# A change to a kernel

A Trainium2 kernel in raw Bass. Each change is traced through the code before it is run; then its result is given, and at the end why.

## The inputs

The reference program's inputs, by name, type and shape:

~~~text
L0_attn_X: float32 [2, 1024, 256]
L0_attn_ln_g: float32 [256]
L0_attn_ln_b: float32 [256]
L0_attn_Wq: float32 [256, 256]
L0_attn_bq: float32 [256]
L0_attn_Wk: float32 [256, 256]
L0_attn_bk: float32 [256]
L0_attn_Wv: float32 [256, 256]
L0_attn_bv: float32 [256]
L0_attn_Wo: float32 [256, 256]
L0_attn_bo: float32 [256]
L0_ffn_U: float32 [8, 256, 64]
L0_ffn_V: float32 [8, 64, 256]
L0_ffn_W1: float32 [256, 256]
L0_ffn_b1: float32 [256]
L0_ffn_W2: float32 [256, 8]
L0_ffn_b2: float32 [8]
~~~

## The kernel

This version passes the check below. Parts that the changes do not touch are left out, as marked.

~~~python
from contextlib import ExitStack
import concourse.bass as bass
from concourse import mybir
ALU = mybir.AluOpType
ACT = mybir.ActivationFunctionType
AX = mybir.AxisListType
F32 = mybir.dt.float32
F32R = mybir.dt.float32r
BF16 = mybir.dt.bfloat16
I32 = mybir.dt.int32
P = 128
HEADS = 16
DH = 16
HPG = 4
VW = 32
CHUNK = 512
TPC = CHUNK // P
LN_EPS = 1e-5
MASKED = -1e30
RSQRT_MAGIC = float(0x5F3759DF)
DVE_RING, ACT_RING = 4, 3
STACKS = 3
PROBS = 3
ROWS = 2 * 3 * DH
def max_units(tiles):
    units = []
    for t in range(tiles):
        for k0 in range(0, (t + 1) * P, CHUNK):
            w = min(CHUNK, (t + 1) * P - k0)
            n = 4 if w == P else 2 if w == 2 * P else 1
            units += [(t, k0, w, tuple(range(j, j + n)), k0 + w == (t + 1) * P) for j in range(0, HPG, n)]
    return units
def score_steps(tiles):
    return [(c, kt, max(kt * P, c * CHUNK), kt == TPC * (c + 1) - 1)
            for c in range(tiles // TPC) for kt in range(TPC * (c + 1))]
# ... lines 36 to 41 left out
    at = [(g, s) for g, c in blocks for s, step in enumerate(steps) if step[0] == c]
# ... lines 43 to 46 left out
    order, issued, due = [], 0, []
# ... lines 48 to 61 left out
    def target(k):
        for (k0, n0), (k1, n1) in zip(course, course[1:]):
            if k < k1:
                return n0 + (n1 - n0) * (k - k0) / (k1 - k0)
        return len(todo)
    issue_max(course[0][1])
    opening, order = order, []
# ... lines 69 to 83 left out
        if 0 < k <= len(at):
            order.append(("value", b, *at[k - 1]))
            g, s = at[k - 1]
            if s == len(steps) - 1 and g + STACKS < groups:
                order += [("stack", b, g + STACKS, c) for c in range(chunks)]
    return opening, order
def woven(*lists):
    at = sorted(((i + 0.5) / len(l), n, i) for n, l in enumerate(lists) for i in range(len(l)))
    return [lists[n][i] for _, n, i in at]
def program_order(batches, groups, tiles, parts):
    C = tiles // TPC
    ks, pairs = range(parts), range(0, tiles, 2)
    def chunk_tiles(c):
        return range(c * TPC, (c + 1) * TPC)
    def begin(b, c):
        return ([("xt", b, c, k) for k in ks] + [("qk", b, m, c, w) for m in ks for w in range(2)]
                + [("stack", b, 0, c)])
    def residual(b, c):
        return [("ot", b, c, k) for k in ks] + [
            ("r1", b, t) for t in pairs if t in chunk_tiles(c)] + [("ln2", b, c * TPC, TPC)]
    def mixture(b, c):
        return ([("x1t", b, c, k) for k in ks], [("h", b, c, k) for k in ks] + [("lg", b, c), ("weigh", b, c)])
    def maps(b, c):
        ts = chunk_tiles(c)
        o = [[("vx", b, t)] * (t in ts) + [("avt", b, t - 1)] * (t - 1 in ts) + [("u", b, t - 2)] * (t - 2 in ts)
             for t in range(ts[0], ts[-1] + 3)]
        return [e for part in o for e in part]
    half = len(pairs) // 2
    vs = [[("v", b, t) for t in pairs] for b in range(batches)]
    third = [[("ln3", b, c * TPC, TPC) for c in range(C)] for b in range(batches)]
    order = ([("load", 0)] + [("ln1", 0, c * TPC, TPC) for c in range(C)] + [("bo", 0)] + begin(0, 0) + begin(0, 1)[:parts])
    for b in range(batches):
        nb = b + 1
        res = [residual(b, c) for c in range(C)]
        mix = [mixture(b, c) for c in range(C)]
        m = [maps(b, c) for c in range(C)]
        beside = {35: res[0][:parts], 36: res[0][parts:parts + 1], 37: res[0][parts + 1:], 41: mix[0][0], 42: mix[0][1][:parts], 43: mix[0][1][parts:], 44: [("alpha", b, 0)] + m[0][:1], 45: m[0][1:2],
                  46: m[0][2:4], 47: m[0][4:6], 48: m[0][6:7], 49: m[0][7:8], 50: m[0][8:9]}
        if nb < batches:
            beside[30] = [("early", nb)]
            beside[38] = [("ln1", nb, 0, TPC)]
            beside[43] += [("ln1", nb, TPC, TPC)]
        if b == 0:
            beside[0], beside[1] = vs[0][1:3], vs[0][3:]
        opening, rest = attention_order(b, groups, tiles, beside)
        stacks = [("stack", b, g, c) for g in range(1, STACKS) for c in range(C)]
        qks = begin(b, 1)[parts:]
        if b == 0:
            order += qks + woven(opening, vs[0][:1]) + stacks
        else:
            order += qks[:3] + woven(qks[3:-1], before[:5], opening[:5]) + qks[-1:]
            order += woven(before[5:], opening[5:], vs[b][:1]) + third[b - 1][1:] + vs[b][1:] + stacks
        order += rest
        turned, mixed = mix[1]
        ot, (r4, r6, n) = res[1][:parts], res[1][parts:]
        if nb < batches:
            first, second = begin(nb, 0), begin(nb, 1)
            before = m[1]
            order += ot + first[:parts] + [r4, r6, n] + first[parts:parts + 2] + m[0][9:]
            order += [("load", nb), ("bo", nb)] + turned + first[parts + 2:parts + 3] + mixed[:parts] + first[parts + 3:]
            order += mixed[parts:] + second[:parts] + [("alpha", b, 1)] + third[b][:1]
        else:
            order += ot + [r4, r6, n] + m[0][9:] + turned + mixed
            order += [("alpha", b, 1)] + m[1][:2] + third[b][:1] + m[1][2:-3] + [("ln3", b, TPC, 2)] + m[1][-3:] + [("ln3", b, TPC + 2, 2)]
    return order
def block_kernel(nc, x, vecs, rows, wq, wk, wv, wo, w1, w2, vt, ut, out):
    NB, S, D = x.shape
    T = S // P
    C = S // CHUNK
    KC = D // P
    E = w2.shape[1]
    ER = vt.shape[1]
    RC = ER // P
    G = HEADS // HPG
    PAIRS = HPG // 2
    units, steps = max_units(T), score_steps(T)
    U, ST = len(units), len(steps)
    order = program_order(NB, G, T, KC)
    x_v = x.rearrange("b (t p) d -> b p t d", p=P)
    out_v = out.rearrange("b (t p) d -> b p t d", p=P)
    with ExitStack() as ctx:
        def sb(name, shape, dt=F32):
            return ctx.enter_context(nc.sbuf_tensor(name, shape, dt))
        def sem(name):
            return ctx.enter_context(nc.semaphore(name))
# ... lines 169 to 175 left out
        cols = sb("cols", [P, 5, KC])
        flat = sb("flat", [P, 2 * D + E])
        ident = sb("ident", [P, P])
        ident_b = sb("ident_b", [P, P], BF16)
        mask = sb("mask", [P, P], BF16)
        x_in = sb("x_in", [P, T, D])
        x1 = sb("x1", [P, T, D])
        qk = sb("qk", [P, 2, 2, C, KC, CHUNK])
        va = sb("va", [P, T, HEADS, VW])
        stq = [sb(f"stq{i}", [P, C, HPG, CHUNK], F32R) for i in range(STACKS)]
        stk = [sb(f"stk{i}", [P, C, PAIRS, CHUNK], F32R) for i in range(STACKS)]
        pr = [sb(f"pr{i}", [P, HPG, CHUNK]) for i in range(PROBS)]
        mx = sb("mx", [P, 2, C, C, HPG, TPC])
        mhl = sb("mhl", [P, 2, 2, HPG, TPC], F32R)
        mrow = sb("mrow", [2 * HPG * TPC, 2, P], F32R)
        av_raw = sb("av_raw", [P, 2, CHUNK])
        rs = sb("rs", [P, TPC, HPG])
        st6 = sb("st6", [P, T, 6])
        mv = sb("mv", [P, T, 2])
        nv = sb("nv", [P, 4, TPC])
        rstd = sb("rstd", [P, T])
# ... lines 197 to 199 left out
        alpha = sb("alpha", [P, C, TPC, E])
        o_t = h_t = sb("o_t", [P, KC, CHUNK])
        x1_t = sb("x1_t", [P, KC, CHUNK])
        avx = sb("avx", [P, 2, ER])
        avt = sb("avt", [P, 2, ER])
        o_sb = y = x1
        early_x, early_xh = ([qk[:, w, w, c].rearrange("p m (t d) -> p (m t) d", d=D) for c in range(C)] for w in range(2))
        xt = pr[2][:].rearrange("p (c k) s -> p c k s", c=C)
        ps = ctx.enter_context(nc.psum_tensor("ps", [P, 8, CHUNK], F32))
        values_bank = ps[:, DVE_RING + ACT_RING, :]
        s_cols = sem("s_cols")
        s_flat = sem("s_flat")
        s_w = {n: sem(f"s_w_{n}") for n in ("qk", "v", "o", "1", "2", "vt", "ut")}
        s_early = sem("s_early")
        s_x = [sem(f"s_x{i}") for i in range(T // 2)]
        s_ident = sem("s_ident")
        s_mask = sem("s_mask")
        s_stack_init = sem("s_stack_init")
        s_minus = sem("s_minus")
        s_ones = sem("s_ones")
        s_bo = sem("s_bo")
        s_dve = sem("s_dve")
        s_xh = sem("s_xh")
        s_act_full = sem("s_act_full")
        s_act_free = sem("s_act_free")
        s_dve_full = sem("s_dve_full")
        s_dve_free = sem("s_dve_free")
        s_high = sem("s_high")
        s_stack = [[sem(f"s_stack{i}_{c}") for c in range(C)] for i in range(STACKS)]
        s_split = sem("s_split")
        s_rows = [sem(f"s_rows{i}") for i in range(2)]
        s_causal = sem("s_causal")
        s_value = sem("s_value")
        s_drain = sem("s_drain")
        s_x1 = sem("s_x1_done")
        s_logits = sem("s_logits")
        s_weighed = sem("s_weighed")
        s_y = sem("s_y")
        s_out = sem("s_out")
        def count(*kinds):
            return {ev: n + 1 for n, ev in enumerate(e for e in order if e[0] in kinds)}
        n_act = count("xt", "score", "ot", "x1t", "h", "avt")
        n_dve = count("qk", "v", "max", "rows", "turn", "r1", "lg", "vx", "u")
        n_high = count("qk")
        n_ln1, n_ln2, n_ln3, n_weigh = count("ln1"), count("ln2"), count("ln3"), count("weigh")
        n_logits = count("lg")
        n_split, n_rows = count("split"), count("rows")
        n_value, n_drain = count("value"), count("drain")
        on_diagonal = [s for s, (c, kt, q0, _) in enumerate(steps) if q0 == kt * P]
        n_causal = {ev: n + 1 for n, ev in enumerate(e for e in order if e[0] == "value" and e[3] in on_diagonal)}
        LOADS = 16 * 6
        def act_bank(ev):
            return ps[:, DVE_RING + (n_act[ev] - 1) % ACT_RING, :]
        def dve_bank(ev):
            return ps[:, (n_dve[ev] - 1) % DVE_RING, :]
        def probs(b, g, s):
            return pr[(n_value["value", b, g, s] - 1) % PROBS]
        def xh(b, c):
            return early_xh[c] if b else pr[0][:, 2 * c:2 * c + 2].rearrange("p h (t d) -> p (h t) d", d=D)
        def stored(b):
            return sum(ev[1] < b for ev in n_ln3)
        def stack_of(b, g):
            return (b * G + g) % STACKS
        def last_step(c):
            return [s for s in range(ST) if steps[s][0] == c][-1]
        def span(c):
            return slice(c * CHUNK, (c + 1) * CHUNK)
        def tile(t):
            return slice(t * P, (t + 1) * P)
        block = ctx.enter_context(nc.Block())
        @block.sync
        def _(sp):
            def weight(dst, src, name):
                sp.dma_start(dst, src.rearrange("(k p) n -> p k n", p=P)).then_inc(s_w[name], 16)
            for ev in order:
                kind, b = ev[:2]
                if kind == "load":
                    for i in range(T // 2):
                        if b and i == 0:
                            sp.wait_ge(s_x1, n_ln2["ln2", b - 1, (C - 1) * TPC, TPC])
                        sp.dma_start(x_in[:, 2 * i:2 * i + 2, :], x_v[b, :, 2 * i:2 * i + 2, :]).then_inc(s_x[i], 16)
                        if b == 0 and i == 1:
                            sp.dma_start(cols[:], vecs.rearrange("p (v k) -> p v k", v=5)).then_inc(s_cols, 16)
                            weight(w_qk[:, :, 0, :], wq, "qk")
                            weight(w_qk[:, :, 1, :], wk, "qk")
                    if b == 0:
                        sp.dma_start(flat[:], rows.partition_broadcast(P)).then_inc(s_flat, 16)
                        weight(w_v[:], wv, "v")
                if kind == "early":
                    for c in range(C):
                        sp.wait_ge(s_stack[stack_of(b - 1, G - 1)][c], LOADS * ((b * G - 1) // STACKS + 1))
                    for c in range(C):
                        sp.dma_start(early_x[c], x_v[b, :, c * TPC:(c + 1) * TPC, :]).then_inc(s_early, 16)
                if kind == "stack":
                    _, _, g, c = ev
                    sp.wait_ge(s_dve_free, n_dve["qk", b, KC - 1, c, 1])
                    n = b * G + g
                    if n < STACKS:
                        sp.wait_ge(s_stack_init, n + 1)
                    else:
                        sp.wait_ge(s_value, n_value["value", *divmod(n - STACKS, G), ST - 1])
                    q, k = stq[stack_of(b, g)], stk[stack_of(b, g)]
                    two, one = slice(0, ROWS * 2 // 3), slice(ROWS * 2 // 3, ROWS)
                    heads = slice(2 * g * DH, 2 * (g + 1) * DH)
                    loads = [(k[two, c], qk[heads, 1, :, c]), (k[one, c], qk[heads, 1, 0, c])]
                    for i in range(2):
                        head = slice((2 * g + i) * DH, (2 * g + i + 1) * DH)
                        high = qk[head, 0, 0, c].rearrange("p m s -> p (m s)").unsqueeze(1)
                        loads += [(q[2 * i * DH:2 * (i + 1) * DH, c, 2 * i:2 * i + 2], high.to_broadcast([DH, 2, KC * CHUNK])),
                                  (q[one.start + i * DH:one.start + (i + 1) * DH, c, 2 * i:2 * i + 2], qk[head, 0, 1, c])]
                    for dst, src in loads:
                        sp.dma_start(dst.bitcast(F32), src).then_inc(s_stack[stack_of(b, g)][c], 16)
                    if n == 0 and c == C - 1:
                        weight(w_o[:], wo, "o")
                        weight(w_1[:], w1, "1")
                        weight(w_2[:], w2, "2")
                        weight(v_t[:], vt, "vt")
                        weight(u_t[:], ut, "ut")
                if kind == "rows":
                    _, _, g, c = ev
                    sp.wait_ge(s_dve_free, n_dve[ev])
                    sp.dma_start(stq[stack_of(b, g)][ROWS:ROWS + 2, c].bitcast(F32),
                                 mrow[:, c, :].bitcast(F32)).then_inc(s_rows[c], 16)
                if kind == "ln3":
                    _, _, t, n = ev
                    sp.wait_ge(s_y, n_ln3[ev])
                    sp.dma_start(out_v[b, :, t:t + n, :], y[:, t:t + n, :]).then_inc(s_out, 16)
            sp.wait_ge(s_out, 16 * stored(NB))
        @block.gpsimd
        def _(pool):
            pool.memset(ident[:], 0.0).then_inc(s_ident, 1)
            pool.memset(stq[0][0:ROWS].bitcast(F32), 0.0).then_inc(s_stack_init, 1)
            pool.wait_ge(s_ident, 1)
            pool.affine_select(out=ident[:], in_=ident[:], compare_op=ALU.not_equal, fill=1.0, base=0,
                               pattern=[[-1, P]], channel_multiplier=1).then_inc(s_ident, 1)
            pool.memset(ident_b[:], 0.0).then_inc(s_mask, 1)
            pool.memset(mask[:], 0.0).then_inc(s_mask, 1)
            pool.wait_ge(s_mask, 2)
            pool.affine_select(out=ident_b[:], in_=ident_b[:], compare_op=ALU.not_equal, fill=1.0, base=0,
                               pattern=[[-1, P]], channel_multiplier=1).then_inc(s_mask, 1)
            pool.affine_select(out=mask[:], in_=mask[:], compare_op=ALU.is_ge, fill=MASKED, base=0,
                               pattern=[[-1, P]], channel_multiplier=1).then_inc(s_mask, 1)
            pool.memset(va[:, :, :, DH:], 1.0).then_inc(s_ones, 1)
            for i in range(1, STACKS):
                pool.memset(stq[i][0:ROWS].bitcast(F32), 0.0).then_inc(s_stack_init, 1)
            pool.wait_ge(s_stack_init, STACKS)
            for i in range(STACKS):
                pool.memset(stk[i][ROWS:ROWS + 2].bitcast(F32), -1.0).then_inc(s_minus, 1)
                pool.wait_ge(s_minus, i + 1)
            for ev in order:
                kind, b = ev[:2]
                if kind == "bo":
                    pool.wait_ge(s_flat, 16)
                    for t in range(T):
                        if t % 2 == 0:
                            pool.wait_ge(s_x[t // 2], 16 * (b + 1))
                        if b == 0 and t % TPC == 0:
                            pool.wait_ge(s_xh, t // TPC + 1)
                        pool.tensor_tensor(x_in[:, t, :], x_in[:, t, :], flat[:, D:2 * D], ALU.add).then_inc(s_bo, 1)
                if kind == "value" and ev in n_causal:
                    _, _, g, s = ev
                    q0 = steps[s][2]
                    blk = probs(b, g, s)[:, :, q0 % CHUNK:q0 % CHUNK + P]
                    pool.wait_ge(s_act_free, n_act["score", b, g, s, HPG - 1])
                    pool.affine_select(out=blk, in_=blk, compare_op=ALU.is_ge, fill=0.0, base=0,
                                       pattern=[[0, HPG], [1, P]], channel_multiplier=-1).then_inc(s_causal, 1)
        @block.scalar
        def _(act):
            act.wait_ge(s_cols, 16)
            nc.scalar.activation(le[:, 0, 0, 0:1], cols[:, 0, 0:1], ACT.Exp)
            for ev in order:
                kind, b = ev[:2]
                if kind in ("xt", "ot", "x1t", "h"):
                    _, _, c, k = ev
                    act.wait_ge(s_act_full, n_act[ev])
                    if kind == "xt":
                        ins = nc.scalar.activation(xt[:, c, k, :], act_bank(ev), ACT.Identity,
                                                   scale=cols[:, 0, k:k + 1], bias=cols[:, 1, k:k + 1])
                    elif kind == "h":
                        ins = nc.scalar.activation(h_t[:, k, :], act_bank(ev), ACT.Relu, bias=cols[:, 4, k:k + 1])
                    else:
                        ins = nc.scalar.activation((o_t if kind == "ot" else x1_t)[:, k, :], act_bank(ev), ACT.Copy)
                    ins.then_inc(s_act_free, 1)
                if kind == "qk":
                    _, _, m, c, w = ev
                    act.wait_ge(s_dve_full, n_dve[ev])
                    nc.scalar.activation(qk[:, w, 0, c, m].bitcast(F32R), dve_bank(ev),
                                         ACT.Identity, bias=cols[:, 2 + w, m:m + 1]).then_inc(s_high, 1)
                if kind == "score":
                    _, _, g, s, j = ev
                    c, kt, q0, _ = steps[s]
                    n = n_value["value", b, g, s]
                    if j == 0 and n > PROBS:
                        act.wait_ge(s_value, n - PROBS)
                    act.wait_ge(s_act_full, n_act[ev])
                    nc.scalar.activation(probs(b, g, s)[:, j, q0 - c * CHUNK:], act_bank(ev)[:, q0 - c * CHUNK:],
                                         ACT.Exp, scale=DH ** -0.5).then_inc(s_act_free, 1)
                if kind == "drain":
                    _, _, g, c = ev
                    act.wait_ge(s_value, n_value["value", b, g, last_step(c)])
                    n = n_drain[ev]
                    if n > 2:
                        before = [e for e in order if e[0] == "drain"][n - 3]
                        act.wait_ge(s_dve_full, n_dve["turn", *before[1:]])
                    nc.scalar.activation(av_raw[:, n % 2, :], values_bank, ACT.Copy).then_inc(s_drain, 1)
                if kind == "weigh":
                    c = ev[2]
                    act.wait_ge(s_logits, n_logits["lg", b, c])
                    nc.scalar.activation(le[:, c], lg[:, c], ACT.Exp).then_inc(s_weighed, 1)
                if kind == "avt":
                    t = ev[2]
                    act.wait_ge(s_act_full, n_act[ev])
                    if t >= 2:
                        act.wait_ge(s_dve_full, n_dve["u", b, t - 2])
                    nc.scalar.activation(avt[:, t % 2, :], act_bank(ev), ACT.Copy).then_inc(s_act_free, 1)
        @block.vector
        def _(dve):
            done = [0]
            def link(ins):
                done[0] += 1
                ins.then_inc(s_dve, 1)
                dve.wait_ge(s_dve, done[0])
            def make_rstd(ts):
                v, i, yy, t = (nv[:, n, :len(ts)] for n in range(4))
                span_ = slice(ts[0], ts[-1] + 1)
                link(nc.vector.tensor_scalar(v, mv[:, span_, 1], LN_EPS, None, ALU.add))
                link(nc.vector.tensor_scalar(i.bitcast(I32), v.bitcast(I32), 1, None, ALU.logical_shift_right))
                link(nc.vector.tensor_scalar(yy.bitcast(I32), i.bitcast(I32), -1.0, RSQRT_MAGIC, ALU.mult, ALU.add))
                for step in range(3):
                    link(nc.vector.tensor_tensor(t, yy, yy, ALU.mult))
                    link(nc.vector.scalar_tensor_tensor(i, t, -0.5, v, ALU.mult, ALU.mult))
                    dst = rstd[:, span_] if step == 2 else yy
                    link(nc.vector.scalar_tensor_tensor(dst, i, 1.5, yy, ALU.add, ALU.mult))
            def layer_norm(ts, dst, src, sem_):
                for t in ts:
                    ins = nc.vector.bn_stats(st6[:, t, :], src[:, t - ts[0], :])
                link(ins)
                for t in ts:
                    ins = nc.vector.bn_aggr(mv[:, t, :], st6[:, t, :])
                link(ins)
                make_rstd(ts)
                for t in ts:
                    ins = nc.vector.tensor_scalar(dst[:, t - ts[0], :], src[:, t - ts[0], :], mv[:, t, 0:1], rstd[:, t:t + 1],
                                                  ALU.subtract, ALU.mult)
                ins.then_inc(sem_, 1)
            for ev in order:
                kind, b = ev[:2]
                if kind == "ln1":
                    _, _, t, n = ev
                    if b == 0:
                        for i in range(t // 2, (t + n) // 2):
                            dve.wait_ge(s_x[i], 16)
                    else:
                        dve.wait_ge(s_early, 16 * C * b)
                    c = t // TPC
                    layer_norm(range(t, t + n), xh(b, c), early_x[c] if b else x_in[:, t:t + n], s_xh)
                if kind == "qk":
                    _, _, m, c, w = ev
                    if n_high[ev] == 1:
                        dve.wait_ge(s_cols, 16)
                        dve.wait_ge(s_flat, 16)
                    dve.wait_ge(s_high, n_high[ev])
                    nc.vector.scalar_tensor_tensor(
                        qk[:, w, 1, c, m].bitcast(F32R), dve_bank(ev), cols[:, 2 + w, m:m + 1],
                        qk[:, w, 0, c, m], ALU.add, ALU.subtract).then_inc(s_dve_free, 1)
                if kind == "v":
                    t = ev[2]
                    dve.wait_ge(s_dve_full, n_dve[ev])
                    nc.vector.tensor_tensor(
                        va[:, t:t + 2, :, 0:DH],
                        dve_bank(ev).rearrange("p (t h d) -> p t h d", t=2, h=HEADS),
                        flat[:, 0:D].rearrange("p (h d) -> p h d", h=HEADS).unsqueeze(1).to_broadcast([P, 2, HEADS, DH]),
                        ALU.add).then_inc(s_dve_free, 1)
                if kind == "max":
                    _, _, g, u = ev
                    t, k0, w, heads, _ = units[u]
                    dve.wait_ge(s_dve_full, n_dve[ev])
                    if t % TPC == 0 and k0 == 0 and heads[0] == 0 and b * G + g >= 2:
                        dve.wait_ge(s_split, n_split["split", *divmod(b * G + g - 2, G), t // TPC])
                    dst = mx[:, g % 2, t // TPC, k0 // CHUNK, heads[0]:heads[-1] + 1, t % TPC]
                    src = dve_bank(ev)[:, 0:len(heads) * w].rearrange("p (h k) -> p h k", k=w)
                    nc.vector.tensor_reduce(dst, src, AX.X, ALU.max).then_inc(s_dve_free, 1)
                    last_max = n_dve[ev]
                if kind == "split":
                    _, _, g, c = ev
                    dve.wait_ge(s_dve_free, last_max)
                    whole = mx[:, g % 2, c, 0]
                    if c:
                        link(nc.vector.tensor_tensor(whole, mx[:, g % 2, c, 0], mx[:, g % 2, c, 1], ALU.max))
                    if b * G + g:
                        dve.wait_ge(s_dve_full, n_dve["rows", *divmod(b * G + g - 1, G), c])
                    link(nc.vector.tensor_copy(mhl[:, c, 0], whole))
                    nc.vector.tensor_tensor(mhl[:, c, 1], whole, mhl[:, c, 0].bitcast(F32),
                                            ALU.subtract).then_inc(s_split, 1)
                if kind == "rows":
                    _, _, g, c = ev
                    dve.wait_ge(s_dve_full, n_dve[ev])
                    if b * G + g:
                        dve.wait_ge(s_rows[c], 16 * (b * G + g))
                    nc.vector.tensor_copy(mrow[:, c, :], dve_bank(ev)[0:2 * HPG * TPC, 0:P]).then_inc(s_dve_free, 1)
                if kind == "turn":
                    _, _, g, c = ev
                    dve.wait_ge(s_dve_full, n_dve[ev])
                    if b and g == 0 and c == 0:
                        dve.wait_ge(s_out, 16 * stored(b))
                    o4 = dve_bank(ev).rearrange("p (t h v) -> p t h v", t=TPC, h=HPG)
                    link(nc.vector.reciprocal(rs[:], o4[:, :, :, DH]))
                    nc.vector.tensor_tensor(
                        o_sb[:, c * TPC:(c + 1) * TPC, g * HPG * DH:(g + 1) * HPG * DH].rearrange(
                            "p t (h d) -> p t h d", h=HPG),
                        o4[:, :, :, 0:DH], rs[:].unsqueeze(3).to_broadcast([P, TPC, HPG, DH]),
                        ALU.mult).then_inc(s_dve_free, 1)
                if kind == "r1":
                    t = ev[2]
                    dve.wait_ge(s_dve_full, n_dve[ev])
                    dve.wait_ge(s_bo, b * T + t + 2)
                    nc.vector.tensor_tensor(x_in[:, t:t + 2, :], dve_bank(ev).rearrange("p (t d) -> p t d", t=2),
                                            x_in[:, t:t + 2, :], ALU.add).then_inc(s_dve_free, 1)
                    dve.wait_ge(s_dve_free, n_dve[ev])
                if kind == "ln2":
                    layer_norm(range(ev[2], ev[2] + ev[3]), x1[:, ev[2]:ev[2] + ev[3]], x_in[:, ev[2]:ev[2] + ev[3]], s_x1)
                if kind == "lg":
                    c = ev[2]
                    dve.wait_ge(s_dve_full, n_dve[ev])
                    b2 = flat[:, 2 * D:].unsqueeze(1).to_broadcast([P, TPC, E])
                    nc.vector.tensor_tensor(lg[:, c], dve_bank(ev)[:, 0:TPC * E].rearrange("p (t e) -> p t e", t=TPC), b2,
                                            ALU.add).then_inc(s_dve_free, 1)
                    dve.wait_ge(s_dve_free, n_dve[ev])
                    link(nc.vector.tensor_reduce(sm[:, c], lg[:, c], AX.X, ALU.max))
                    nc.vector.tensor_tensor(lg[:, c], lg[:, c], sm[:, c].unsqueeze(2).to_broadcast([P, TPC, E]),
                                            ALU.subtract).then_inc(s_logits, 1)
                if kind == "alpha":
                    c = ev[2]
                    dve.wait_ge(s_weighed, n_weigh["weigh", b, c])
                    link(nc.vector.tensor_reduce(sm[:, c], le[:, c], AX.X, ALU.add))
                    link(nc.vector.reciprocal(sm[:, c], sm[:, c]))
                    link(nc.vector.tensor_tensor(alpha[:, c], le[:, c], sm[:, c].unsqueeze(2).to_broadcast([P, TPC, E]),
                                                 ALU.mult))
                if kind == "vx":
                    t = ev[2]
                    dve.wait_ge(s_dve_full, n_dve[ev])
                    if t >= 2:
                        dve.wait_ge(s_act_full, n_act["avt", b, t - 2])
                    nc.vector.tensor_tensor(
                        avx[:, t % 2, :].rearrange("p (e r) -> p e r", e=E),
                        dve_bank(ev).rearrange("p (e r) -> p e r", e=E),
                        alpha[:, t // TPC, t % TPC, :].unsqueeze(2).to_broadcast([P, E, ER // E]),
                        ALU.mult).then_inc(s_dve_free, 1)
                if kind == "u":
                    t = ev[2]
# ... lines 550 to 555 left out
        def _(pe):
            def take_act(ev):
                if n_act[ev] > ACT_RING:
                    pe.wait_ge(s_act_free, n_act[ev] - ACT_RING)
                return act_bank(ev)
            def take_dve(ev):
                if n_dve[ev] > DVE_RING:
                    pe.wait_ge(s_dve_free, n_dve[ev] - DVE_RING)
                return dve_bank(ev)
            def weights(name, b, n=16):
                if b == 0:
                    pe.wait_ge(s_w[name], n)
            def turn(bank, src, k):
                for i in range(TPC):
                    last = nc.tensor.transpose(bank[:, tile(i)], src[:, i, tile(k)], ident[:])
                return last
            def product(out_, lhs, rhs, n):
                for k in range(n):
                    last = nc.tensor.matmul(out_, lhs(k), rhs(k), start=(k == 0), stop=(k == n - 1))
                return last
            pe.wait_ge(s_ident, 2)
            for ev in order:
                kind, b = ev[:2]
                if kind in ("xt", "ot", "x1t"):
# ... lines 580 to 584 left out
                    if kind == "ot":
                        pe.wait_ge(s_dve_free, n_dve["turn", b, G - 1, c])
                        src = o_sb[:, c * TPC:(c + 1) * TPC]
                    if kind == "x1t":
                        pe.wait_ge(s_x1, n_ln2["ln2", b, c * TPC, TPC])
                        src = x1[:, c * TPC:(c + 1) * TPC]
                    turn(bank, src, k).then_inc(s_act_full, 1)
                if kind == "qk":
                    _, _, m, c, w = ev
                    bank = take_dve(ev)
                    weights("qk", b, 32)
                    pe.wait_ge(s_act_free, n_act["xt", b, c, KC - 1])
                    product(bank, lambda k: w_qk[:, k, w, tile(m)], lambda k: xt[:, c, k, :], KC).then_inc(s_dve_full, 1)
                if kind == "v":
                    t = ev[2]
                    bank = take_dve(ev)
                    weights("v", b)
                    for i in range(2):
                        c, n = divmod(t + i, TPC)
                        last = product(bank[:, i * D:(i + 1) * D], lambda k: xt[:, c, k, tile(n)], lambda k: w_v[:, k, :], KC)
                    last.then_inc(s_dve_full, 1)
                if kind == "max":
                    _, _, g, u = ev
                    t, k0, w, heads, diagonal = units[u]
                    q, k = stq[stack_of(b, g)], stk[stack_of(b, g)]
                    if t % TPC == 0 and k0 == 0 and heads[0] == 0:
                        pe.wait_ge(s_stack[stack_of(b, g)][t // TPC], LOADS * ((b * G + g) // STACKS + 1))
                        if b == 0 and g == 0:
                            pe.wait_ge(s_mask, 4)
                    bank = take_dve(ev)
                    for i, j in enumerate(heads):
                        last = nc.tensor.matmul(bank[:, i * w:(i + 1) * w], q[0:ROWS, t // TPC, j, tile(t % TPC)],
                                                k[0:ROWS, k0 // CHUNK, j % 2, 0:w], start=True, stop=not diagonal)
                        if diagonal:
                            last = nc.tensor.matmul(bank[:, (i + 1) * w - P:(i + 1) * w], ident_b[:], mask[:],
                                                    start=False, stop=True)
                    last.then_inc(s_dve_full, 1)
                if kind == "rows":
                    _, _, g, c = ev
                    pe.wait_ge(s_split, n_split["split", b, g, c])
                    nc.tensor.transpose(take_dve(ev)[0:2 * HPG * TPC, 0:P],
                                        mhl[:, c].rearrange("p a h t -> p (a h t)").bitcast(F32),
                                        ident[:]).then_inc(s_dve_full, 1)
                if kind == "score":
                    _, _, g, s, j = ev
                    c, kt, q0, _ = steps[s]
                    if kt == 0 and j == 0:
                        if b == g == c == 0:
                            pe.wait_ge(s_minus, STACKS)
                        pe.wait_ge(s_rows[c], 16 * (b * G + g + 1))
                    bank = take_act(ev)
                    nc.tensor.matmul(bank[:, q0 - c * CHUNK:], stk[stack_of(b, g)][0:ROWS + 2, kt // TPC, j % 2, tile(kt % TPC)],
                                     stq[stack_of(b, g)][0:ROWS + 2, c, j, q0 - c * CHUNK:],
                                     start=True, stop=True).then_inc(s_act_full, 1)
                if kind == "value":
                    _, _, g, s = ev
                    c, kt, q0, ends = steps[s]
                    if ev in n_causal:
                        pe.wait_ge(s_causal, n_causal[ev])
                    else:
                        pe.wait_ge(s_act_free, n_act["score", b, g, s, HPG - 1])
                    if n_value[ev] == 1:
                        pe.wait_ge(s_ones, 1)
                    if g == 0:
                        pe.wait_ge(s_dve_free, n_dve["v", b, kt // 2 * 2])
                    if kt == 0:
                        if n_drain["drain", b, g, c] > 1:
# ... lines 652 to 657 left out
                if kind == "turn":
# ... lines 659 to 662 left out
                    for i in range(TPC):
                        last = nc.tensor.transpose(bank[:, tile(i)], av_raw[:, n % 2, tile(i)], ident[:])
                    last.then_inc(s_dve_full, 1)
                if kind == "r1":
                    t = ev[2]
                    bank = take_dve(ev)
                    weights("o", b)
                    pe.wait_ge(s_act_free, n_act["ot", b, t // TPC, KC - 1])
                    for i in range(2):
                        last = product(bank[:, i * D:(i + 1) * D], lambda k: o_t[:, k, tile((t + i) % TPC)], lambda k: w_o[:, k, :], KC)
                    last.then_inc(s_dve_full, 1)
                if kind == "h":
                    _, _, c, m = ev
                    bank = take_act(ev)
                    weights("1", b)
                    pe.wait_ge(s_act_free, n_act["x1t", b, c, KC - 1])
                    product(bank, lambda k: w_1[:, k, tile(m)], lambda k: x1_t[:, k, :], KC).then_inc(s_act_full, 1)
                if kind == "lg":
                    c = ev[2]
                    bank = take_dve(ev)
                    weights("2", b)
                    pe.wait_ge(s_act_free, n_act["h", b, c, KC - 1])
                    for i in range(TPC):
                        last = product(bank[:, i * E:(i + 1) * E], lambda k: h_t[:, k, tile(i)],
# ... lines 687 to 706 left out
def kernel(**inputs):
# ... lines 708 to 712 left out
    D = x.shape[-1]
    n = D // P
    def by_pairs(v):
        return v.reshape(-1, HEADS // HPG, 2, n, DH).transpose(0, 3, 1, 2, 4).reshape(v.shape)
    def by_partition(v):
        return v.reshape(n, P).T
# ... lines 719 to 730 left out
    for name, v in ins.items():
        v = np.ascontiguousarray(v)
        arrays[f"in_{name}"] = v
        args.append(nc.dram_tensor(f"in_{name}", v.shape, mybir.dt.from_np(v.dtype), kind="ExternalInput").ap())
    out = nc.dram_tensor("out_y", x.shape, mybir.dt.from_np(x.dtype), kind="ExternalOutput").ap()
# ... lines 736 to 739 left out
~~~

## The check

Each version is built for the chip and then run in the instruction-level simulator with its race detector on. The run must end, and the outputs must be finite and agree with the reference within bounds. A version can fail by a data race, a semaphore race, a deadlock, NaN or inf, wrong values, a read of memory that it has not written, or a refusal by the build. The simulator fills memory that was never written with NaN and refuses most reads of bytes that still belong to an earlier tile.

## Change 1, to the kernel above

~~~diff
--- before.py
+++ after.py
@@ -5,7 +5,6 @@
 ACT = mybir.ActivationFunctionType
 AX = mybir.AxisListType
 F32 = mybir.dt.float32
-F32R = mybir.dt.float32r
 BF16 = mybir.dt.bfloat16
 I32 = mybir.dt.int32
 P = 128
@@ -21,7 +20,9 @@
 DVE_RING, ACT_RING = 4, 3
 STACKS = 3
 PROBS = 3
-ROWS = 2 * 3 * DH
+TERMS, PARTS = 6, 3
+ROWS = TERMS * DH
+RES = 3
 def max_units(tiles):
     units = []
     for t in range(tiles):
@@ -87,6 +88,20 @@
             if s == len(steps) - 1 and g + STACKS < groups:
                 order += [("stack", b, g + STACKS, c) for c in range(chunks)]
     return opening, order
+def with_parts(order):
+    out, pending, age = [], None, 0
+    for ev in order:
+        if pending and ev[0] == "stack":
+            out.append(pending)
+            pending = None
+        out.append(ev)
+        age += 1
+        if pending and (ev[0] == "qk" or age > 3):
+            out.append(pending)
+            pending = None
+        if ev[0] == "qk":
+            pending, age = ("part", *ev[1:]), 0
+    return out
 def woven(*lists):
     at = sorted(((i + 0.5) / len(l), n, i) for n, l in enumerate(lists) for i in range(len(l)))
     return [lists[n][i] for _, n, i in at]
@@ -155,10 +170,9 @@
     ER = vt.shape[1]
     RC = ER // P
     G = HEADS // HPG
-    PAIRS = HPG // 2
     units, steps = max_units(T), score_steps(T)
     U, ST = len(units), len(steps)
-    order = program_order(NB, G, T, KC)
+    order = with_parts(program_order(NB, G, T, KC))
     x_v = x.rearrange("b (t p) d -> b p t d", p=P)
     out_v = out.rearrange("b (t p) d -> b p t d", p=P)
     with ExitStack() as ctx:
@@ -180,14 +194,16 @@
         mask = sb("mask", [P, P], BF16)
         x_in = sb("x_in", [P, T, D])
         x1 = sb("x1", [P, T, D])
-        qk = sb("qk", [P, 2, 2, C, KC, CHUNK])
+        qk_raw = sb("qk_raw", [P, 2, C, PARTS * KC * CHUNK // 2])
+        res = sb("res", [P, RES, CHUNK])
         va = sb("va", [P, T, HEADS, VW])
-        stq = [sb(f"stq{i}", [P, C, HPG, CHUNK], F32R) for i in range(STACKS)]
-        stk = [sb(f"stk{i}", [P, C, PAIRS, CHUNK], F32R) for i in range(STACKS)]
+        stq = [sb(f"stq{i}", [P, C, HPG, CHUNK], BF16) for i in range(STACKS)]
+        stk = [sb(f"stk{i}", [P, C, HPG, CHUNK], BF16) for i in range(STACKS)]
         pr = [sb(f"pr{i}", [P, HPG, CHUNK]) for i in range(PROBS)]
         mx = sb("mx", [P, 2, C, C, HPG, TPC])
-        mhl = sb("mhl", [P, 2, 2, HPG, TPC], F32R)
-        mrow = sb("mrow", [2 * HPG * TPC, 2, P], F32R)
+        mres = sb("mres", [P, HPG, TPC])
+        mhl = sb("mhl", [P, 2, PARTS, HPG, TPC], BF16)
+        mrow = sb("mrow", [PARTS * HPG * TPC, 2, P], BF16)
         av_raw = sb("av_raw", [P, 2, CHUNK])
         rs = sb("rs", [P, TPC, HPG])
         st6 = sb("st6", [P, T, 6])
@@ -203,7 +219,7 @@
         avx = sb("avx", [P, 2, ER])
         avt = sb("avt", [P, 2, ER])
         o_sb = y = x1
-        early_x, early_xh = ([qk[:, w, w, c].rearrange("p m (t d) -> p (m t) d", d=D) for c in range(C)] for w in range(2))
+        early_x, early_xh = ([qk_raw[:, w, c, 0:TPC * D].rearrange("p (t d) -> p t d", d=D) for c in range(C)] for w in range(2))
         xt = pr[2][:].rearrange("p (c k) s -> p c k s", c=C)
         ps = ctx.enter_context(nc.psum_tensor("ps", [P, 8, CHUNK], F32))
         values_bank = ps[:, DVE_RING + ACT_RING, :]
@@ -214,7 +230,6 @@
         s_x = [sem(f"s_x{i}") for i in range(T // 2)]
         s_ident = sem("s_ident")
         s_mask = sem("s_mask")
-        s_stack_init = sem("s_stack_init")
         s_minus = sem("s_minus")
         s_ones = sem("s_ones")
         s_bo = sem("s_bo")
@@ -225,6 +240,8 @@
         s_dve_full = sem("s_dve_full")
         s_dve_free = sem("s_dve_free")
         s_high = sem("s_high")
+        s_mid = sem("s_mid")
+        s_low = sem("s_low")
         s_stack = [[sem(f"s_stack{i}_{c}") for c in range(C)] for i in range(STACKS)]
         s_split = sem("s_split")
         s_rows = [sem(f"s_rows{i}") for i in range(2)]
@@ -240,14 +257,14 @@
             return {ev: n + 1 for n, ev in enumerate(e for e in order if e[0] in kinds)}
         n_act = count("xt", "score", "ot", "x1t", "h", "avt")
         n_dve = count("qk", "v", "max", "rows", "turn", "r1", "lg", "vx", "u")
-        n_high = count("qk")
+        n_high, n_part = count("qk"), count("part")
         n_ln1, n_ln2, n_ln3, n_weigh = count("ln1"), count("ln2"), count("ln3"), count("weigh")
         n_logits = count("lg")
         n_split, n_rows = count("split"), count("rows")
         n_value, n_drain = count("value"), count("drain")
         on_diagonal = [s for s, (c, kt, q0, _) in enumerate(steps) if q0 == kt * P]
         n_causal = {ev: n + 1 for n, ev in enumerate(e for e in order if e[0] == "value" and e[3] in on_diagonal)}
-        LOADS = 16 * 6
+        LOADS = 16 * 12
         def act_bank(ev):
             return ps[:, DVE_RING + (n_act[ev] - 1) % ACT_RING, :]
         def dve_bank(ev):
@@ -258,6 +275,10 @@
             return early_xh[c] if b else pr[0][:, 2 * c:2 * c + 2].rearrange("p h (t d) -> p (h t) d", d=D)
         def stored(b):
             return sum(ev[1] < b for ev in n_ln3)
+        def part(w, c, n):
+            return parts(w, c)[:, n]
+        def parts(w, c):
+            return qk_raw[:, w, c].bitcast(BF16).rearrange("p (n m s) -> p n m s", n=PARTS, m=KC)
         def stack_of(b, g):
             return (b * G + g) % STACKS
         def last_step(c):
@@ -292,23 +313,23 @@
                         sp.dma_start(early_x[c], x_v[b, :, c * TPC:(c + 1) * TPC, :]).then_inc(s_early, 16)
                 if kind == "stack":
                     _, _, g, c = ev
-                    sp.wait_ge(s_dve_free, n_dve["qk", b, KC - 1, c, 1])
+                    sp.wait_ge(s_low, n_part["part", b, KC - 1, c, 1])
                     n = b * G + g
-                    if n < STACKS:
-                        sp.wait_ge(s_stack_init, n + 1)
-                    else:
+                    if n >= STACKS:
                         sp.wait_ge(s_value, n_value["value", *divmod(n - STACKS, G), ST - 1])
                     q, k = stq[stack_of(b, g)], stk[stack_of(b, g)]
-                    two, one = slice(0, ROWS * 2 // 3), slice(ROWS * 2 // 3, ROWS)
-                    heads = slice(2 * g * DH, 2 * (g + 1) * DH)
-                    loads = [(k[two, c], qk[heads, 1, :, c]), (k[one, c], qk[heads, 1, 0, c])]
                     for i in range(2):
                         head = slice((2 * g + i) * DH, (2 * g + i + 1) * DH)
-                        high = qk[head, 0, 0, c].rearrange("p m s -> p (m s)").unsqueeze(1)
-                        loads += [(q[2 * i * DH:2 * (i + 1) * DH, c, 2 * i:2 * i + 2], high.to_broadcast([DH, 2, KC * CHUNK])),
-                                  (q[one.start + i * DH:one.start + (i + 1) * DH, c, 2 * i:2 * i + 2], qk[head, 0, 1, c])]
-                    for dst, src in loads:
-                        sp.dma_start(dst.bitcast(F32), src).then_inc(s_stack[stack_of(b, g)][c], 16)
+                        heads = slice(2 * i, 2 * i + 2)
+                        q_parts = parts(0, c)[head].rearrange("p n m s -> p n (m s)")
+                        k_parts = parts(1, c)[head].rearrange("p n m s -> p n (m s)")
+                        row = 0
+                        for part_of_q, parts_of_k in ((0, 3), (1, 2), (2, 1)):
+                            rows_ = slice(row, row + parts_of_k * DH)
+                            row = rows_.stop
+                            same = q_parts[:, part_of_q:part_of_q + 1].to_broadcast([DH, parts_of_k, KC * CHUNK])
+                            sp.dma_start(k[rows_, c, heads], k_parts[:, 0:parts_of_k]).then_inc(s_stack[stack_of(b, g)][c], 16)
+                            sp.dma_start(q[rows_, c, heads], same).then_inc(s_stack[stack_of(b, g)][c], 16)
                     if n == 0 and c == C - 1:
                         weight(w_o[:], wo, "o")
                         weight(w_1[:], w1, "1")
@@ -318,8 +339,7 @@
                 if kind == "rows":
                     _, _, g, c = ev
                     sp.wait_ge(s_dve_free, n_dve[ev])
-                    sp.dma_start(stq[stack_of(b, g)][ROWS:ROWS + 2, c].bitcast(F32),
-                                 mrow[:, c, :].bitcast(F32)).then_inc(s_rows[c], 16)
+                    sp.dma_start(stq[stack_of(b, g)][ROWS:ROWS + PARTS, c], mrow[:, c, :]).then_inc(s_rows[c], 16)
                 if kind == "ln3":
                     _, _, t, n = ev
                     sp.wait_ge(s_y, n_ln3[ev])
@@ -328,7 +348,6 @@
         @block.gpsimd
         def _(pool):
             pool.memset(ident[:], 0.0).then_inc(s_ident, 1)
-            pool.memset(stq[0][0:ROWS].bitcast(F32), 0.0).then_inc(s_stack_init, 1)
             pool.wait_ge(s_ident, 1)
             pool.affine_select(out=ident[:], in_=ident[:], compare_op=ALU.not_equal, fill=1.0, base=0,
                                pattern=[[-1, P]], channel_multiplier=1).then_inc(s_ident, 1)
@@ -340,11 +359,9 @@
             pool.affine_select(out=mask[:], in_=mask[:], compare_op=ALU.is_ge, fill=MASKED, base=0,
                                pattern=[[-1, P]], channel_multiplier=1).then_inc(s_mask, 1)
             pool.memset(va[:, :, :, DH:], 1.0).then_inc(s_ones, 1)
-            for i in range(1, STACKS):
-                pool.memset(stq[i][0:ROWS].bitcast(F32), 0.0).then_inc(s_stack_init, 1)
-            pool.wait_ge(s_stack_init, STACKS)
+            pool.wait_ge(s_ones, 1)
             for i in range(STACKS):
-                pool.memset(stk[i][ROWS:ROWS + 2].bitcast(F32), -1.0).then_inc(s_minus, 1)
+                pool.memset(stk[i][ROWS:ROWS + PARTS], -1.0).then_inc(s_minus, 1)
                 pool.wait_ge(s_minus, i + 1)
             for ev in order:
                 kind, b = ev[:2]
@@ -356,6 +373,11 @@
                         if b == 0 and t % TPC == 0:
                             pool.wait_ge(s_xh, t // TPC + 1)
                         pool.tensor_tensor(x_in[:, t, :], x_in[:, t, :], flat[:, D:2 * D], ALU.add).then_inc(s_bo, 1)
+                if kind == "part":
+                    _, _, m, c, w = ev
+                    pool.wait_ge(s_mid, n_part[ev])
+                    pool.tensor_tensor(part(w, c, 2)[:, m], res[:, n_part[ev] % RES], part(w, c, 1)[:, m],
+                                       ALU.subtract).then_inc(s_low, 1)
                 if kind == "value" and ev in n_causal:
                     _, _, g, s = ev
                     q0 = steps[s][2]
@@ -383,8 +405,12 @@
                 if kind == "qk":
                     _, _, m, c, w = ev
                     act.wait_ge(s_dve_full, n_dve[ev])
-                    nc.scalar.activation(qk[:, w, 0, c, m].bitcast(F32R), dve_bank(ev),
+                    nc.scalar.activation(part(w, c, 0)[:, m], dve_bank(ev),
                                          ACT.Identity, bias=cols[:, 2 + w, m:m + 1]).then_inc(s_high, 1)
+                if kind == "part":
+                    _, _, m, c, w = ev
+                    act.wait_ge(s_dve_free, n_dve["qk", b, m, c, w])
+                    nc.scalar.activation(part(w, c, 1)[:, m], res[:, n_part[ev] % RES], ACT.Copy).then_inc(s_mid, 1)
                 if kind == "score":
                     _, _, g, s, j = ev
                     c, kt, q0, _ = steps[s]
@@ -459,9 +485,11 @@
                         dve.wait_ge(s_cols, 16)
                         dve.wait_ge(s_flat, 16)
                     dve.wait_ge(s_high, n_high[ev])
+                    if n_high[ev] > RES:
+                        dve.wait_ge(s_low, n_high[ev] - RES)
                     nc.vector.scalar_tensor_tensor(
-                        qk[:, w, 1, c, m].bitcast(F32R), dve_bank(ev), cols[:, 2 + w, m:m + 1],
-                        qk[:, w, 0, c, m], ALU.add, ALU.subtract).then_inc(s_dve_free, 1)
+                        res[:, n_high[ev] % RES], dve_bank(ev), cols[:, 2 + w, m:m + 1],
+                        part(w, c, 0)[:, m], ALU.add, ALU.subtract).then_inc(s_dve_free, 1)
                 if kind == "v":
                     t = ev[2]
                     dve.wait_ge(s_dve_full, n_dve[ev])
@@ -489,14 +517,15 @@
                     if b * G + g:
                         dve.wait_ge(s_dve_full, n_dve["rows", *divmod(b * G + g - 1, G), c])
                     link(nc.vector.tensor_copy(mhl[:, c, 0], whole))
-                    nc.vector.tensor_tensor(mhl[:, c, 1], whole, mhl[:, c, 0].bitcast(F32),
-                                            ALU.subtract).then_inc(s_split, 1)
+                    link(nc.vector.tensor_tensor(mres[:], whole, mhl[:, c, 0], ALU.subtract))
+                    link(nc.vector.tensor_copy(mhl[:, c, 1], mres[:]))
+                    nc.vector.tensor_tensor(mhl[:, c, 2], mres[:], mhl[:, c, 1], ALU.subtract).then_inc(s_split, 1)
                 if kind == "rows":
                     _, _, g, c = ev
                     dve.wait_ge(s_dve_full, n_dve[ev])
                     if b * G + g:
                         dve.wait_ge(s_rows[c], 16 * (b * G + g))
-                    nc.vector.tensor_copy(mrow[:, c, :], dve_bank(ev)[0:2 * HPG * TPC, 0:P]).then_inc(s_dve_free, 1)
+                    nc.vector.tensor_copy(mrow[:, c, :], dve_bank(ev)[0:PARTS * HPG * TPC, 0:P]).then_inc(s_dve_free, 1)
                 if kind == "turn":
                     _, _, g, c = ev
                     dve.wait_ge(s_dve_full, n_dve[ev])
@@ -614,7 +643,7 @@
                     bank = take_dve(ev)
                     for i, j in enumerate(heads):
                         last = nc.tensor.matmul(bank[:, i * w:(i + 1) * w], q[0:ROWS, t // TPC, j, tile(t % TPC)],
-                                                k[0:ROWS, k0 // CHUNK, j % 2, 0:w], start=True, stop=not diagonal)
+                                                k[0:ROWS, k0 // CHUNK, j, 0:w], start=True, stop=not diagonal)
                         if diagonal:
                             last = nc.tensor.matmul(bank[:, (i + 1) * w - P:(i + 1) * w], ident_b[:], mask[:],
                                                     start=False, stop=True)
@@ -622,9 +651,8 @@
                 if kind == "rows":
                     _, _, g, c = ev
                     pe.wait_ge(s_split, n_split["split", b, g, c])
-                    nc.tensor.transpose(take_dve(ev)[0:2 * HPG * TPC, 0:P],
-                                        mhl[:, c].rearrange("p a h t -> p (a h t)").bitcast(F32),
-                                        ident[:]).then_inc(s_dve_full, 1)
+                    nc.tensor.matmul(take_dve(ev)[0:PARTS * HPG * TPC, 0:P], mhl[:, c].rearrange("p a h t -> p (a h t)"),
+                                     ident_b[:], start=True, stop=True).then_inc(s_dve_full, 1)
                 if kind == "score":
                     _, _, g, s, j = ev
                     c, kt, q0, _ = steps[s]
@@ -633,8 +661,8 @@
                             pe.wait_ge(s_minus, STACKS)
                         pe.wait_ge(s_rows[c], 16 * (b * G + g + 1))
                     bank = take_act(ev)
-                    nc.tensor.matmul(bank[:, q0 - c * CHUNK:], stk[stack_of(b, g)][0:ROWS + 2, kt // TPC, j % 2, tile(kt % TPC)],
-                                     stq[stack_of(b, g)][0:ROWS + 2, c, j, q0 - c * CHUNK:],
+                    nc.tensor.matmul(bank[:, q0 - c * CHUNK:], stk[stack_of(b, g)][0:ROWS + PARTS, kt // TPC, j, tile(kt % TPC)],
+                                     stq[stack_of(b, g)][0:ROWS + PARTS, c, j, q0 - c * CHUNK:],
                                      start=True, stop=True).then_inc(s_act_full, 1)
                 if kind == "value":
                     _, _, g, s = ev
~~~

### Trace

1. Hunks in order.
- Constants: `F32R` goes; `TERMS, PARTS = 6, 3`, `ROWS` stays 96, `RES = 3`.
- `with_parts` inserts one `part` event per `qk`; `PAIRS` goes.
- Buffers: `qk` becomes `qk_raw`; `res` and `mres` are new; `stq`, `stk`, `mhl`, `mrow` become BF16; `stk` has 4 heads; `early_x`/`early_xh` are re-aliased.
- Semaphores: `s_stack_init` goes; `s_mid`, `s_low` come. `LOADS` is 16*12. Helpers `part`, `parts` are added.
- SP: the stack wait and its loads, and the `rows` DMA.
- Pool: `stq` memsets go, the `-1.0` rows become 3, and `part` work is added.
- ACT: `qk` writes part 0, `part` writes part 1.
- DVE: `qk` writes `res`, `split` makes three terms, `rows` copies 48 partitions.
- PE: index `j` instead of `j % 2`, `rows` by matmul, score over 99 rows.

2. Does every `qk` get its `part` soon enough? First trip: `qk(0,0,0,0)` sets `pending`, age 0. The next event `qk(...,1)` is appended and then the old part follows. At the last qk of `begin`, the next event is `stack`, and `if pending and ev[0] == "stack"` puts the part before it. In the gap `first[parts:parts+2] + m[0][9:]`, the three map events and `load` give age 4, so the part follows `load`. Parts keep qk order, so `n_part` of a part equals `n_high` of its qk, and the key `("part", b, KC-1, c, 1)` exists.

3. Can the new waits form a cycle? For qk n: ACT waits `s_dve_full`, then increments `s_high`. DVE waits `s_high` n and, if n > 3, `s_low` n-3. ACT's part waits `s_dve_free`, Pool's part waits `s_mid` n, SP's stack waits `s_low`. For n = 4, `s_low` 1 is needed. Part 1 stands right after qk 2 at the latest, before qk 4. In general part n-3 is no later than just after qk n-2. Each wait points to an earlier event in the common order, or to the same event on an engine that comes first in it, and Pool's `bo` waits on `load` and `s_xh`, which are earlier too. No cycle.

4. Who owns a `res` slot? DVE qk 1 writes slot 1; ACT reads it after `s_dve_free`; Pool reads it after `s_mid` 1. DVE qk 4 writes slot 1 after `s_low` 1, which Pool raises after ACT's read, on which it waited. Pool also reads part 1, written by the ACT instruction carrying `s_mid`. DVE reads part 0 after `s_high`. ACT and DVE read the same PSUM bank only in that order.

5. Are the views sized right? With D = 256, KC = 2, C = 2: `qk_raw` holds 3*2*512/2 = 1536 fp32 = 3072 bf16 per (w,c), equal to n=3, m=2, s=512. `early_x` takes 1024 fp32, i.e. parts 0 and 1 of one (w,c). SBUF: `qk` goes from 32768 to 24576 bytes, `res` adds 6144, each `stq` halves to 8192, `stk` stays 8192. The sum falls.

6. Stack loads. For i = 0: rows 0:48, 48:80, 80:96, heads 0:2; i = 1: the same rows, heads 2:4. The destination `k[0:48, c, 0:2]` has 48*1024 elements, the source [16, 3, 1024] likewise. In element order, row p*3+n receives k part n of dimension p. The q source, broadcast over the same middle dimension, gives row p*3+n q part 0 of dimension p, so the rows pair. The next ones give q1 with k0,k1, and q2 with k0. Six products in 96 rows. Source partitions advance only in dim 0, as the Trainium skill on DMA requires. `by_pairs` puts head 2i+m at partitions (2g+i)*16, half m, which `(m s)` sends to head slot 2i+m; hence index `j`. DMAs: 2*3*2 = 12, and `LOADS` is 192.

7. With the zeroing memsets gone, is any stack byte unwritten? Both i cover all four heads of rows 0:96 in `stq` and `stk`. Rows 96:99 of `stk` come from the Pool memset, awaited by `s_minus` 3. Rows 96:99 of `stq` come from the `rows` DMA, awaited by `s_rows`. No hole. The removed `s_stack_init` waits guarded only those memsets; `n >= STACKS` still waits `s_value`.

8. Row maxima. `mhl[:, c]` is [128, 48]; the matmul with `ident_b` yields [48, 128]. `ident_b` is ready: PE passed `s_mask` 4 at the first max. Source 48*128 = 6144 elements, destination 3*4*512 = 6144; partition a*16+h*4+t lands in row a at head h, column t*128. With -1 in `stk` the score loses all three parts of the maximum. bf16 terms are exact in this product with an fp32 result.

9. `mres` is one buffer: does the next split overwrite it under the unlinked last subtraction? Before `link(... mres[:] ...)` the next split issues `link(nc.vector.tensor_copy(mhl[:, c, 0], whole))` and waits for its completion. DVE is a strict FIFO per the Trainium skill on PSUM, and `layer_norm` already lets one link on the last of several `bn_stats` cover the earlier ones. The subtraction is behind that wait. The mid and low reads of `mres` follow linked writes. PE's read of the previous `mhl[:, c]` is awaited through `rows`.

10. Does the next batch overwrite parts still being loaded? Completion of SP's DMAs is not FIFO, so groups 1 and 2 are checked apart from the wait on group 3's two stack semaphores. `early` stands beside position 30. With 12 steps per group and the chunks interleaved, group 2's chunk 1 begins at 32, but its `rows` event falls before position 30. Its scores need the `rows` event, on which SP waits `s_dve_free`. That count follows PE's max for group 2, which waited on that stack; groups 0 and 1 came earlier. The exact placement inside `attention_order` is left out; the score dependence alone forces rows only before the scores at 32. DVE writes `early_xh` (k parts 0, 1) after `s_early`. ACT's new part 0 in chunk c comes after PE's `xt` transposes of that chunk; Pool's part 2 is later still.

11. Operand legality: Pool's subtraction touches SBUF only. Pool, DVE and ACT write bf16 only to SBUF. PSUM is written in fp32. Partition starts 0 and 96 are quadrant starts. `F32R` might stand in omitted lines 169 to 175, but `w_qk` and `w_v` multiply F32 `xt`; no printed use remains.

12. Weighing: no certain fault. The riskiest new access is the early overwrite of two parts of q and k, closed by the `rows` waits together with the group 3 stack waits; next is `res`, closed by `s_low` n-RES. What remains is builder behaviour for the narrowing bitcast. The forecast is that the version passes.

Verdict before the run: it passes the check (chance of passing: 84 in 100).

### Result

The version passed the check. It also gave the right result on a Trainium2 chip.

## Why change 1 passed

A near version failed with a data race:

~~~text
RaceCondition: Serialization hazard (Pool instruction with Q7 core 6 writing SBUF partitions 96-111 then Pool instruction with Q7 core 0 writing SBUF partitions 96-111): the earlier instruction is Pool instruction #12 and engine Pool is only synchronized with Pool instructions through #9 when the current instruction issues; two Q7 cores both reading, or both writing, the same 16 SBUF partitions at the same time can corrupt data and hang the Pool engine (seen on trn2 hardware). Make the Pool engine wait for the earlier instruction's completion before it issues the current one.
Earlier instruction:
[cut]
~~~

From that version to this one:

~~~diff
--- before.py
+++ after.py
@@ -360,6 +360,8 @@
                                pattern=[[-1, P]], channel_multiplier=1).then_inc(s_mask, 1)
             pool.memset(va[:, :, :, DH:], 1.0).then_inc(s_ones, 1)
+            pool.wait_ge(s_ones, 1)
             for i in range(STACKS):
                 pool.memset(stk[i][ROWS:ROWS + PARTS], -1.0).then_inc(s_minus, 1)
+                pool.wait_ge(s_minus, i + 1)
             for ev in order:
                 kind, b = ev[:2]
~~~

The place that could most easily have broken is Pool's `-1.0` memset. `pool.memset(va[:, :, :, DH:], 1.0)` starts at partition 0, so its core 6 serves partitions 96-111. `stk[i][ROWS:ROWS + PARTS]` starts at 96, so its core 0 serves the same group. The tensors differ, but the message's rule concerns two Q7 cores on the same 16 partitions, and consecutive Pool instructions are no barrier between cores (the Trainium skill on GPSIMD).

The near version lacks both waits, and its message names core 6, then core 0, both writing 96-111, with the earlier instruction not waited for. The pair's text is cut; likely it is the `va` memset and the first `stk` memset. `pool.wait_ge(s_ones, 1)` orders them here.

The kernel before the change had `pool.wait_ge(s_stack_init, STACKS)` at that spot. The change removed it with the `stq` memsets; the `s_ones` wait takes its place. `pool.wait_ge(s_minus, i + 1)` protects the other side: after the last `stk` memset on core 0, the next full-height Pool work, such as `bo`, uses core 6 on those partitions. A version lacking only one of the waits was not run.

The trace in hindsight. No single step decided it: steps 3, 4, 6 and 7 close the data paths, but none looks at Pool's cores. Step 7 is false in "guarded only those memsets": `pool.wait_ge(s_stack_init, STACKS)` also held the `stk` memsets behind the `va` memset, and `wait_ge(s_ones, 1)` now does that. Step 1 leaves that new wait out. Step 2 is too general in "At the last qk of `begin`, the next event is `stack`": for `b > 0`, `woven(qks[3:-1], before[:5], opening[:5])` puts other events between the last chunk-1 qk and its `stack`, and the part then follows through `age > 3`, still before the `stack`. Step 10 rests partly on the left-out `attention_order` for where `early` falls. The passing result settles for the simulator the doubts on the early overwrite and the `bitcast(BF16)` view; the chip run gave the right result too.

To carry over. When a change removes Pool instructions together with their wait, check each remaining neighbouring pair whose operands start at different partitions: count the Q7 cores from each start, and require a completion wait where two different cores serve the same 16 partitions, even in different tensors.
